# A change to a kernel

A Trainium2 kernel in raw Bass. Each change is traced through the code before it is run; then its result is given, and at the end why.

## The inputs

From the reference program:

~~~python
kernel_name = 'mk_conv_attn_hybrid_d2_conv_nchw256_r2_8558f2'
~~~

The reference program's inputs, by name, type and shape:

~~~text
x: float32 [8, 128, 32, 32]
L0_conv_dw_w: float32 [128, 1, 3, 3]
L0_conv_dw_b: float32 [128]
L0_conv_om_w: float32 [216, 128]
L0_conv_om_b: float32 [216]
L0_conv_vp_w: float32 [128, 128]
L0_conv_vp_b: float32 [128]
L0_conv_op_w: float32 [128, 128]
L1_attn_Wq: float32 [128, 256]
L1_attn_bq: float32 [256]
L1_attn_Wk: float32 [128, 256]
L1_attn_bk: float32 [256]
L1_attn_Wv: float32 [128, 128]
L1_attn_bv: float32 [128]
L1_attn_Wo: float32 [128, 128]
L1_attn_bo: float32 [128]
L1_attn_rel_bias: float32 [8, 65]
L1_attn_ln1_g: float32 [128]
L1_attn_ln1_b: float32 [128]
L1_attn_W_lin: float32 [128, 128]
L1_attn_b_lin: float32 [128]
L1_attn_ln2_g: float32 [128]
L1_attn_ln2_b: float32 [128]
L1_ffn_Wr: float32 [128, 8]
L1_ffn_br: float32 [8]
L1_ffn_ln_g: float32 [8, 128]
L1_ffn_ln_b: float32 [8, 128]
L1_ffn_W1: float32 [8, 128, 512]
L1_ffn_b1: float32 [8, 512]
L1_ffn_W2: float32 [8, 512, 128]
L1_ffn_b2: float32 [8, 128]
~~~

## The kernel

This version passes the check below. Parts that the changes do not touch are left out, as marked.

~~~python
from contextlib import ExitStack
import concourse.bass as bass
from concourse import mybir
ALU = mybir.AluOpType
ACT = mybir.ActivationFunctionType
AX = mybir.AxisListType
F32 = mybir.dt.float32
I32 = mybir.dt.int32
BF16 = mybir.dt.bfloat16
U32 = mybir.dt.uint32
P = 128
IMAGES, SIDE = 8, 32
PIX = SIDE * SIDE
TOK = IMAGES * PIX
CH = 512
HALF = SIDE // 2
NCH = TOK // CH
TPC = CH // P
GROUPS, CG, K = 8, 16, 9
GK = GROUPS * K
WIN5 = 25
PAD3, PAD5 = SIDE + 2, SIDE + 4
HEADS, DK, DV = 8, 32, 16
REACH = 32
QB = 32
QW = QB + 2 * REACH
UB = 4
EXPERTS, HID = 8, 512
HC = HID // P
NEG = -1e9
REGION = TOK + P
BLOCKS = 2 * TOK // P + EXPERTS
# ... lines 33 to 35 left out
ROW = P + 4
NBX = 8
EPS = 1e-5
def sb(nc, st, name, shape, dt=F32):
    return st.enter_context(nc.sbuf_tensor(name, shape, dt))
def ps(nc, st, name, shape=(P, CH), dt=F32):
    return st.enter_context(nc.psum_tensor(name, list(shape), dt))
def sem(nc, st, name):
    return st.enter_context(nc.semaphore(name))
def front(nc, d, X, VP, OM, flag):
    with ExitStack() as st:
        ident = sb(nc, st, "f_ident", [P, P])
# ... lines 48 to 69 left out
        PT = 3
# ... lines 71 to 78 left out
        cleared = sem(nc, st, "f_cleared")
# ... lines 80 to 99 left out
        with nc.Block() as block:
# ... lines 101 to 139 left out
            def _(dve):
# ... lines 141 to 144 left out
                for n in range(IMAGES):
                    dve.wait_ge(x_in[n // 2], 32)
                    for h in range(2):
                        last = dve.bn_stats(stats[:, n, h, :], X[:, n * PIX + h * CH:n * PIX + (h + 1) * CH])
                    last.then_inc(folded, 1)
                for n in range(IMAGES):
                    dve.wait_ge(folded, n + 1)
                    last = dve.bn_aggr(mv[:, n, :], stats[:, n, :, :])
# ... lines 153 to 167 left out
                def taps(n, j):
# ... lines 169 to 171 left out
                    for k in range(PT, K):
                        for h in range(2):
                            out = omin[j][:, h * CH:(h + 1) * CH].rearrange("p (a b) -> p a b", a=HALF)
                            src = xnp[j][:, k // 3 + h * HALF:k // 3 + (h + 1) * HALF, k % 3:k % 3 + SIDE]
                            if k == PT:
                                dve.wait_ge(dw_done, n * 2 + h + 1)
                                before = p_dw[h][:].rearrange("p (a b) -> p a b", a=HALF)
                            else:
                                dve.wait_ge(tap_done, n * TD + 2 * (k - PT - 1) + h + 1)
                                before = out
# ... lines 182 to 207 left out
            def _(pe):
# ... lines 209 to 217 left out
                def offsets(n, j):
                    if not isinstance(n, int) or n:
                        pe.wait_ge(om_out, n * 4)
                    for q in range(4):
                        pe.wait_ge(tap_done, n * TD + (TD - 1 + q // 2))
                        for t in range(2):
                            last = pe.matmul(p_om[q][:, t * 3 * GK:(t + 1) * 3 * GK],
# ... lines 225 to 227 left out
                def image(n, j):
# ... lines 229 to 235 left out
                    for h in range(2):
                        if not isinstance(n, int) or n:
                            pe.wait_ge(tap_done, n * TD - TD + h + 1)
                        for k in range(PT):
                            last = pe.matmul(p_dw[h][:], diag[k][:],
# ... lines 241 to 250 left out
def sample_fast(nc, d, X, VP, OM):
    ROWS = 3 * GROUPS * 5
    pool_taps = (1, 5, 8, 12, 15, 19, 22)
    dve_taps = [t for t in range(WIN5) if t not in pool_taps]
    TAPS = dict(a=dve_taps[1::2], b=dve_taps[0::2], c=pool_taps)
    kind = {t: k for k in TAPS for t in TAPS[k]}
# ... lines 257 to 261 left out
    with ExitStack() as st:
        ident = sb(nc, st, "s_ident", [P, P], BF16)
# ... lines 264 to 267 left out
        MY = sb(nc, st, "s_MY", [P, 3, TPC, GK])
        PR = sb(nc, st, "s_PR", [P, 3, 3, TPC, GK])
# ... lines 270 to 277 left out
        NB = 5
# ... lines 279 to 284 left out
        cleared = sem(nc, st, "s_cleared")
# ... lines 286 to 317 left out
        with nc.Block() as block:
# ... lines 319 to 325 left out
            def _(pool):
# ... lines 327 to 329 left out
                def chunk(c, j, n):
                    for t in range(WIN5):
                        if kind[t] == "b" and t != TAPS["b"][0]:
                            b = TAPS["b"].index(t)
                            pool.wait_ge(mul, c * ND + dve_taps.index(t) + 1)
                            if b == 1:
                                if not known(c) or c >= 2:
                                    pool.wait_ge(outp, c - 1)
                                before = prod_b[0][:]
                            else:
                                pool.wait_ge(summed, c * (NBT - 1) + b - 1)
                                before = acc[j][:]
# ... lines 342 to 405 left out
            def _(dve):
                flat = "p r t k -> p r (t k)"
                WEIGHT_STEPS = 17
                def weights(c, k):
# ... lines 410 to 421 left out
                    elif k < 6:
                        if k == 3:
                            dve.wait_ge(step, b + 3)
                        for r, q, op in (((0, 2, ALU.max), (1, 2, ALU.max)), ((2, 2, ALU.max), (0, 0, ALU.min)),
                                         ((1, 0, ALU.min), (2, 0, ALU.min)))[k - 3]:
                            ins = dve.scalar_tensor_tensor(PR[:, r, q], ox, 0.0, MY[:, r], op, ALU.mult)
# ... lines 428 to 459 left out
                def multiply(c, n, h, t):
# ... lines 461 to 473 left out
                    dve.tensor_tensor(out[:].rearrange("p (a b) -> p a b", a=HALF),
                                      p_bc[t % NB][:].rearrange("p (a b) -> p a b", a=HALF),
                                      window(n, h, t), ALU.mult).then_inc(mul, 1)
# ... lines 477 to 503 left out
            def _(pe):
                pe.wait_ge(cast, 2)
                def turn(c, r):
                    if r == 0:
                        pe.wait_ge(low, c + 1)
                    if not known(c) or c * 3 + r:
                        pe.wait_ge(stored, c * 3 + r)
                    for q in range(2 * r, min(2 * r + 2, 5)):
                        for t in range(TPC):
                            last = pe.transpose(p_tr[0:ROWS, q % 2, t * P:(t + 1) * P],
                                                parts[:, t, q].rearrange("p a b -> p (a b)"), ident[:])
                    last.then_inc(turned, 1)
# ... lines 516 to 567 left out
def sample_general(nc, d, X, VP, OM, flag):
    TPI = PIX // P
    with ExitStack() as st:
        ident = sb(nc, st, "g_ident", [P, P])
# ... lines 572 to 579 left out
        AGT = sb(nc, st, "g_AGT", [P, TPI, P])
        VC = sb(nc, st, "g_VC", [P, PIX])
        VT = sb(nc, st, "g_VT", [P, TPI, P])
        S = sb(nc, st, "g_S", [P, P])
        ST = sb(nc, st, "g_ST", [P, P])
        p_tr = [ps(nc, st, f"g_ptr{i}") for i in range(2)]
        p_s = ps(nc, st, "g_ps", (P, P))
# ... lines 587 to 605 left out
        with nc.Block() as block:
            @block.sync
            def _(sp):
                far = sp.value_load(flag[0:1, 0:1])
                with sp.If(far > 0):
                    for n in range(IMAGES):
                        sp.dma_start(X[:, n * PIX:(n + 1) * PIX], d["x"][n]).then_inc(w_in, 16)
                    for dst, src in ((ident, "c_ident"), (opT, "op_wT"), (pix, "c_pixel"), (kern, "c_kernel"),
                                     (line, "c_line")):
                        sp.dma_start(dst[:], d[src]).then_inc(w_in, 16)
                sp.nop()
            @block.vector
            def _(dve):
                far = dve.value_load(flag[0:1, 0:1])
                with dve.If(far > 0):
                    dve.wait_ge(w_in, 16 * (IMAGES + 5))
                    with dve.Fori(0, IMAGES) as n:
# ... lines 623 to 626 left out
                        with dve.Fori(0, TPI) as t:
# ... lines 628 to 641 left out
                            dve.tensor_tensor(
                                W[0][:], W[0][:], OM[:, bass.ds(c, 1), 2 * GK:3 * GK]
                                .rearrange("p o k -> p k o").to_broadcast([P, GK, SIDE]),
                                ALU.mult).then_inc(part, 1)
                            with dve.Fori(0, GROUPS) as g:
                                cg = c * GROUPS + g
                                dve.wait_ge(turned, cg * 2)
                                for k in range(K):
# ... lines 650 to 654 left out
                                    dve.tensor_tensor(out, wy, wx, ALU.mult).then_inc(part, 1)
# ... lines 656 to 662 left out
                            dve.tensor_copy(S[:], p_s[:]).then_inc(sout, 1)
# ... lines 664 to 670 left out
            def _(act):
                far = act.value_load(flag[0:1, 0:1])
                with act.If(far > 0):
                    with act.Fori(0, IMAGES) as n:
                        for h in range(2):
                            act.wait_ge(vturn, n + 1)
                            act.activation(VT[:, h * 4:h * 4 + 4].rearrange("p m c -> p (m c)"), p_tr[h][:],
                                           ACT.Copy).then_inc(vout, 1)
                        with act.Fori(0, TPI) as t:
# ... lines 680 to 686 left out
                            with act.Fori(0, GROUPS) as g:
                                cg = c * GROUPS + g
                                act.wait_ge(applied, cg)
                                for h in range(2):
                                    act.wait_ge(turned, cg * 2 + h + 1)
                                    act.activation(AGT[:, h * 4:h * 4 + 4].rearrange("p m c -> p (m c)"),
                                                   p_tr[h][:], ACT.Copy).then_inc(moved, 1)
                act.nop()
            @block.tensor
            def _(pe):
                far = pe.value_load(flag[0:1, 0:1])
                with pe.If(far > 0):
                    pe.wait_ge(w_in, 16 * (IMAGES + 5))
                    with pe.Fori(0, IMAGES) as n:
                        pe.wait_ge(image, n + 1)
                        pe.wait_ge(moved, n * (TPI * (2 + 2 * GROUPS)))
                        for m in range(TPI):
                            last = pe.transpose(p_tr[m // 4][:, (m % 4) * P:(m % 4 + 1) * P],
                                                VC[:, m * P:(m + 1) * P], ident[:])
                        last.then_inc(vturn, 1)
                        with pe.Fori(0, TPI) as t:
                            c = n * TPI + t
                            with pe.Fori(0, GROUPS) as g:
# ... lines 710 to 713 left out
                                for m in range(TPI):
                                    last = pe.transpose(p_tr[m // 4][:, (m % 4) * P:(m % 4 + 1) * P],
                                                        AG[:, m * P:(m + 1) * P], ident[:])
                                    if m % 4 == 3:
                                        last.then_inc(turned, 1)
                                pe.wait_ge(moved, c * (2 + 2 * GROUPS) + 2 + 2 * g + 2)
                                for m in range(TPI):
                                    last = pe.matmul(p_s[:, bass.ds(g * CG, CG)], AGT[:, m, :],
                                                     VT[:, m, bass.ds(g * CG, CG)],
                                                     start=(m == 0), stop=(m == TPI - 1))
                                last.then_inc(applied, 1)
                            pe.wait_ge(sout, c + 1)
                            pe.transpose(p_st[:], S[:], ident[:]).then_inc(sturn, 1)
# ... lines 727 to 746 left out
        self.ident = sb(nc, st, "k_ident", [P, P])
        self.eps = sb(nc, st, "k_eps", [P, 1])
def token_norm(nc, d, X, XA, const):
    LAGS = 1
    with ExitStack() as st:
        center, ones, eps = const.center, const.ones, const.eps
        sq = [sb(nc, st, f"n_sq{k}", [P, CH]) for k in range(4)]
        p_c = [ps(nc, st, f"n_pc{k}") for k in range(4)]
        p_v = [ps(nc, st, f"n_pv{k}") for k in range(4)]
        w_in = sem(nc, st, "n_w_in")
        cleared = sem(nc, st, "n_cleared")
# ... lines 758 to 762 left out
        with nc.Block() as block:
            @block.sync
            def _(sp):
                for dst, src in ((center, "c_center"), (ones, "c_ones"), (const.ident, "c_ident")):
                    sp.dma_start(dst[:], d[src]).then_inc(w_in, 16)
            @block.gpsimd
            def _(pool):
                nc.gpsimd.memset(eps[:], EPS).then_inc(cleared, 1)
                nc.gpsimd.memset(XA[:, :, 0:REACH], 0.0).then_inc(cleared, 1)
                nc.gpsimd.memset(XA[:, :, REACH + PIX:], 0.0).then_inc(cleared, 1)
# ... lines 773 to 787 left out
            def _(act):
                act.preload_act_table_set("natural_log_exp_and_others")
                act.wait_ge(cleared, 3)
                def step(s, k, h):
# ... lines 792 to 796 left out
                    if within(s - 1):
                        b = (k - 1) % 4
                        act.wait_ge(varied, s)
                        act.activation(sq[b][:], p_v[b][:], ACT.Ln, bias=eps[:]).then_inc(inverted, 1)
# ... lines 801 to 804 left out
            def _(dve):
                with dve.Fori(0, NCH // 4) as i:
                    for k in range(4):
                        c = i * 4 + k
                        dve.wait_ge(inverted, c * 2 + 2)
                        off = REACH + (k % 2) * CH
                        dve.tensor_tensor(XA[:, bass.ds(i * 2 + k // 2, 1), off:off + CH]
                                          .rearrange("p o w -> p (o w)"), p_c[k][:], sq[k][:],
                                          ALU.mult).then_inc(written, 1)
def attention(nc, d, XA, const):
    PADA = PIX + 2 * REACH
    VW = DV + 1
    NU = TOK // (UB * QB)
# ... lines 818 to 824 stand in the diff
        wq = sb(nc, st, "a_wq", [P, 2, P])
        wk = sb(nc, st, "a_wk", [P, 2, P])
        wv = sb(nc, st, "a_wv", [P, P])
        wo = sb(nc, st, "a_wo", [P, P])
        bq = sb(nc, st, "a_bq", [P, 2])
# ... lines 830 to 838 stand in the diff
        PT = [sb(nc, st, f"a_PT{b}", [QW, NT, P]) for b in range(2)]
        nm = sb(nc, st, "a_nm", [P, 2, NT])
# ... lines 841 to 851 stand in the diff
        cleared = sem(nc, st, "a_cleared")
        staged = sem(nc, st, "a_staged")
        made = sem(nc, st, "a_made")
        act_took = sem(nc, st, "a_act_took")
        dve_took = sem(nc, st, "a_dve_took")
        scored = sem(nc, st, "a_scored")
        biased = sem(nc, st, "a_biased")
        maxed = sem(nc, st, "a_maxed")
        powered = sem(nc, st, "a_powered")
        turned = sem(nc, st, "a_turned")
        pt_dve = sem(nc, st, "a_pt_dve")
        pt_act = sem(nc, st, "a_pt_act")
        mixed = sem(nc, st, "a_mixed")
        scaled = sem(nc, st, "a_scaled")
        oturned = sem(nc, st, "a_oturned")
        ostored = sem(nc, st, "a_ostored")
        NW = 8
        LEAD = [(0, "q", 0, 0), (0, "q", 1, 0), (0, "k", 0, 0), (0, "k", 1, 0), (0, "v", 0, 0), (0, "v", 1, 0),
                (0, "v", 2, 0), (0, "v", 3, 0), (0, "k", 0, 1), (0, "k", 1, 1)]
        def plan(s):
            known = isinstance(s, int)
            ahead, keys, out = not known or s + 1 < NS, not known or s + 2 < NS, not known or s > 0
            return ([(0, "q", m, s + 1) for m in range(2)] * ahead + [(1, "k", m, s + 2) for m in range(2)] * keys
                    + [(2, "v", m, s + 1) for m in range(2)] * ahead + [(2, "o", 0, s - 1)] * out
                    + [(3, "v", m, s + 1) for m in range(2, 4)] * ahead)
        PER = len(plan(1))
        FIRST = len(LEAD) + len(plan(0))
        def start(s):
            if not isinstance(s, int) or 0 < s <= NS - 2:
                return s * PER + (FIRST - PER), s * (PER - 2) + (FIRST - 4 - (PER - 2)), s * 2 + 2
            kinds = [x[1] for x in LEAD + [y for h in range(s) for y in plan(h)]]
            return len(kinds), len(kinds) - kinds.count("q"), kinds.count("q")
        def numbered(s, unit=None):
            lead = isinstance(s, int) and s < 0
            items = LEAD if lead else plan(s)
            n0, d0, a0 = (0, 0, 0) if lead else start(s)
            if lead:
                before = []
            elif isinstance(s, int) and s == 0:
                before = [x[1] for x in LEAD]
            else:
                prev = plan(s - 1)
                before = [x[1] for x in prev] if len(prev) >= 3 else [x[1] for x in plan(s - 2) + prev]
            kinds = before + [x[1] for x in items]
            listed = []
            for i, item in enumerate(items):
                bank = (n0 + i) % 3 if isinstance(n0, int) else (FIRST + i) % 3
                here = [x[1] for x in items[:i]]
                at = len(before) + i - 3
                need = None
                if at >= 0:
                    q = kinds[at] == "q"
                    tail = kinds[at + 1:len(before) + i]
                    back = tail.count("q") if q else len(tail) - tail.count("q")
                    now = (a0 + here.count("q")) if q else (d0 + len(here) - here.count("q"))
                    need = (act_took if q else dve_took, now - back)
                if unit is None or item[0] == unit:
                    listed.append((item, n0 + i, bank, need))
            return listed
        def halves(eng, body):
            for s in range(2):
                body(s, s)
            with eng.Fori(0, (NS - 4) // 4) as i:
                for k in range(4):
                    body(i * 4 + (k + 2), (k + 2) % 4, i * 2 + (k + 2) // 2)
            for s in range(NS - 2, NS):
                body(s, s % 4)
        with nc.Block() as block:
            @block.sync
            def _(sp):
                for dst, src in ((wq, "wq"), (wk, "wk"), (wv, "wv"), (wo, "wo"), (bq, "bq"),
                                 (bk, "bk"), (bo, "bo")):
# ... lines 924 to 961 stand in the diff
                        pe.wait_ge(*need)
                    out = p_m[bank]
                    if kind in "qk":
                        w = wq if kind == "q" else wk
                        n, h = (img[kind] if img else (s // 2, s % 2))
                        src = XA[:, bass.ds(n, 1), REACH + h * CH:REACH + (h + 1) * CH] \
                            .rearrange("p o w -> p (o w)")
                        last = pe.matmul(out[:], w[:, m, :], src, start=True, stop=True)
                    elif kind == "v":
                        pe.wait_ge(staged, s + 1)
                        j = img["ring"] if img else s % 2
                        for b in range(UB):
                            at = (m * UB + b) * QB
                            last = pe.matmul(out[0:QW, b * P:(b + 1) * P], XS[j][:, at:at + QW], wv[:],
                                             start=True, stop=True)
                    else:
                        pe.wait_ge(ostored, (s + 1) * US)
                        j = (img["ring"] if img else s % 2)
                        last = pe.matmul(out[:], wo[:], OT[j][:], start=True, stop=True)
                    last.then_inc(made, 1)
                def scores(t, place, u, lead):
                    j, kj, hf = place % 2, (place // 2) % 2, place % 2
                    if lead:
                        pe.wait_ge(act_took, lead[0])
# ... lines 986 to 999 stand in the diff
                        for k in range(NT // 2):
                            o = b * (NT // 2) + k
# ... lines 1002 to 1008 stand in the diff
                    pe.wait_ge(pt_dve, t + 1)
                    pe.wait_ge(pt_act, t + 1)
                    if not isinstance(t, int) or t:
                        pe.wait_ge(scaled, t * 2)
                        pe.wait_ge(ostored, t)
                    for o in range(HEADS):
# ... lines 1015 to 1021 stand in the diff
                    pe.wait_ge(scaled, t * 2 + 2)
                    if not isinstance(t, int) or t:
                        pe.wait_ge(ostored, t)
                    pe.transpose(p_o[:, HEADS * VW:HEADS * VW + P], O[u % 2][:], ident[:])\
                      .then_inc(oturned, 1)
                for x in numbered(-1):
                    product(*x)
                scores(0, 0, 0, (2, 8))
                def body(s, place, n=None):
                    loop = n is not None
                    known = isinstance(s, int)
                    if loop:
                        img = dict(q=(n + (place % 2), (place + 1) % 2), k=(n + 1, place % 2))
                    for u in range(US):
                        t = s * US + u
                        if not known or t + 1 < NU:
                            nxt = (u + 1) // US
                            lead = None
                            if nxt:
                                _, dn, an = start(s)
                                lead = (an + 2, dn + (2 if not known or s + 2 < NS else 0))
                            scores(t + 1, (place + nxt) % 4, (u + 1) % US, lead)
                        if not known or t >= 2:
                            turn_out(t - 2, u)
                        due = numbered(s, u)
                        for k, x in enumerate(due):
                            if k == 1:
                                turn(t, u)
                            if loop:
                                ring = (place + 1) % 2
                                product(*x, img=dict(img, ring=ring))
                            else:
                                product(*x)
                        if len(due) < 2:
                            turn(t, u)
                        if not known or t >= 1:
                            if u == 1:
                                pe.wait_ge(dve_took, start(s)[1])
                            mix(t - 1, place if u else (place - 1) % 4, (u - 1) % US)
                halves(pe, body)
                turn_out(NU - 2, US)
                mix(NU - 1, (NS - 1) % 4, US - 1)
                turn_out(NU - 1, US + 1)
                n_all = start(NS)
                product((0, "o", 0, NS - 1), n_all[0], n_all[0] % 3, (dve_took, n_all[1]))
# ... lines 1067 to 1082 stand in the diff
                        act.activation(E[u % 2][:, o, :], E[u % 2][:, o, :], ACT.Exp,
                                       bias=nm[:, u % 2, o:o + 1]).then_inc(powered, 1)
                def copy_pt(t, u):
# ... lines 1086 to 1092 stand in the diff
                                   p_o[:, HEADS * VW:HEADS * VW + P], ACT.Copy).then_inc(ostored, 1)
                for x in numbered(-1):
                    if x[0][1] == "q":
                        take(*x, 0)
                exps(0, 0)
                def body(s, place, n=None):
                    known = isinstance(s, int)
                    for u in range(US):
                        t = s * US + u
                        if not known or t >= 2:
                            copy_out(t - 2, place if u >= 2 else (place - 1) % 4, (u - 2) % US)
                        for x in numbered(s, u):
                            if x[0][1] == "q":
                                take(*x, (place + 1) % 2)
                        if not known or t + 1 < NU:
                            exps(t + 1, u + 1)
                        copy_pt(t, u)
                halves(act, body)
                copy_out(NU - 2, (NS - 1) % 4, US - 2)
                copy_out(NU - 1, (NS - 1) % 4, US - 1)
# ... lines 1113 to 1119 stand in the diff
                def take(item, number, bank, need, ring, kj, kh, n, h):
                    _, kind, m, s = item
                    dve.wait_ge(made, number + 1)
                    if kind == "k":
                        at = REACH + kh * CH
                        dve.tensor_scalar(KT[kj][:, m, at:at + CH], p_m[bank][:], bk[:, m:m + 1], None,
                                          ALU.add).then_inc(dve_took, 1)
                    elif kind == "v":
                        dve.tensor_tensor(V[ring][:, m * UB:(m + 1) * UB, :, 0:DV],
                                          p_m[bank][0:QW].rearrange("p (b h w) -> p b h w", b=UB, h=HEADS),
                                          bv[0:QW].rearrange("p (o h w) -> p o h w", o=1, h=HEADS)
                                          .to_broadcast([QW, UB, HEADS, DV]), ALU.add).then_inc(dve_took, 1)
                    else:
                        cols = XA[:, bass.ds(n, 1), REACH + h * CH:REACH + (h + 1) * CH] \
                            .rearrange("p o w -> p (o w)")
                        dve.scalar_tensor_tensor(cols, p_m[bank][:], bo[:], cols, ALU.add, ALU.add)\
                           .then_inc(dve_took, 1)
                def soft(t, place, u):
                    which = 0 if (place % 2, u) == (0, 0) else 2 if (place % 2, u) == (1, US - 1) else 1
                    dve.wait_ge(scored, t + 1)
# ... lines 1140 to 1148 stand in the diff
                       .then_inc(maxed, 1)
                def copy_pt(t, u):
# ... lines 1151 to 1157 stand in the diff
                        dve.wait_ge(oturned, t - 1)
                    po = p_o[:, 0:HEADS * VW].rearrange("p (h w) -> p h w", h=HEADS)
                    dve.reciprocal(rsum[:, u % 2, :], po[:, :, DV]).then_inc(scaled, 1)
                    dve.wait_ge(scaled, t * 2 + 1)
                    dve.tensor_tensor(O[u % 2][:].rearrange("p (h w) -> p h w", h=HEADS), po[:, :, 0:DV],
                                      rsum[:, u % 2, :].rearrange("p (h o) -> p h o", o=1)
                                      .to_broadcast([P, HEADS, DV]), ALU.mult).then_inc(scaled, 1)
                stage(0, 0, 0, 0)
                for x in numbered(-1):
                    if x[0][1] != "q":
                        take(*x, 0, 0, x[0][3], 0, 0)
                stage(1, 1, 0, 1)
                dve.wait_ge(masked, 5)
                soft(0, 0, 0)
                def body(s, place, n=None):
                    known = isinstance(s, int)
                    n_ = s // 2 if known else n
                    for u in range(US):
                        t = s * US + u
                        if not known or t + 1 < NU:
                            soft(t + 1, (place + (u + 1) // US) % 4, (u + 1) % US)
                        for x in numbered(s, u):
                            if x[0][1] != "q":
                                take(*x, (place + 1) % 2, (place // 2 + 1) % 2, place % 2,
                                     n_ if place % 2 else n_ - 1, (place + 1) % 2)
                        copy_pt(t, u)
                        if not known or t >= 1:
                            scale(t - 1, u - 1)
                        if u == US - 1 and (not known or s + 2 < NS):
                            stage(s + 2, place % 2, n_ + 1, place % 2)
                halves(dve, body)
                scale(NU - 1, US - 1)
                n_all = start(NS)
                take((0, "o", 0, NS - 1), n_all[0], n_all[0] % 3, None, 0, 0, 0, IMAGES - 1, 1)
def feed_forward(nc, d, X, XA, const):
    LAGS = 4
    with ExitStack() as st:
        center, ones, eps = const.center, const.ones, const.eps
        lin = sb(nc, st, "l_lin", [P, P])
        vec = sb(nc, st, "l_vec", [P, 5])
        g1, b1, bl, g2, b2 = (vec[:, k:k + 1] for k in range(5))
        blin = sb(nc, st, "l_blin", [P, 1])
        sq1 = [sb(nc, st, f"l_sq1{k}", [P, CH]) for k in range(2)]
        sq2 = [sb(nc, st, f"l_sq2{k}", [P, CH]) for k in range(2)]
# ... lines 1202 to 1204 left out
        p_c1 = [ps(nc, st, f"l_pc1{k}") for k in range(2)]
        p_c2 = [ps(nc, st, f"l_pc2{k}") for k in range(2)]
        p_v1 = ps(nc, st, "l_pv1")
        p_v2 = ps(nc, st, "l_pv2")
        p_l = ps(nc, st, "l_pl")
# ... lines 1210 to 1218 left out
        with nc.Block() as block:
            @block.sync
            def _(sp):
                for dst, src in ((lin, "w_lin"), (vec, "mid_vec")):
                    sp.dma_start(dst[:], d[src]).then_inc(w_in, 16)
            @block.tensor
            def _(pe):
# ... lines 1226 to 1228 left out
                def step(s, k, h):
# ... lines 1230 to 1255 left out
                    if within(c):
                        if some(c, 2):
                            pe.wait_ge(scaled[0], c - 1)
                        pe.matmul(p_c1[k][:], center[:],
                                  XA[:, bass.ds(h, 1), REACH + k * CH:REACH + (k + 1) * CH]
# ... lines 1261 to 1264 left out
            def _(act):
                act.preload_act_table_set("natural_log_exp_and_others")
                act.wait_ge(w_in, 32)
                def invert(c, which, p_v, sq):
                    act.wait_ge(varied[which], c + 1)
                    act.activation(sq[:], p_v[:], ACT.Ln, bias=eps[:]).then_inc(inverted[which], 1)
                    act.wait_ge(inverted[which], c * 2 + 1)
                    act.activation(sq[:], sq[:], ACT.Exp, scale=-0.5).then_inc(inverted[which], 1)
                def square(c, which, p_c, sq):
                    act.wait_ge(centered[which], c + 1)
                    if some(c, 2):
                        act.wait_ge(scaled[which], c - 1)
                    act.activation(sq[:], p_c[:], ACT.Square).then_inc(squared[which], 1)
                def step(s, k, h):
# ... lines 1279 to 1283 left out
                    if within(c):
# ... lines 1285 to 1289 left out
                        act.activation(y[k][:], p_l[:], ACT.Relu, bias=blin[:]).then_inc(clipped, 1)
# ... lines 1291 to 1296 left out
            def _(dve):
# ... lines 1298 to 1300 left out
                def step(s, k, h):
# ... lines 1302 to 1315 left out
                    if within(c):
# ... lines 1317 to 1319 left out
                        dve.scalar_tensor_tensor(xs[1 - k][:], p_c1[1 - k][:], g1, sq1[1 - k][:],
                                                 ALU.mult, ALU.mult).then_inc(scaled[0], 1)
                skewed(dve, NCH, LAGS, step, 2, LAGS + 2)
def dispatch(nc, d, X, const, ew, table, slots):
    LAGS = 4
    NT = 2 * TPC
    GRP = NCH // 2
    NR = 21
    with ExitStack() as st:
        center, ones, ident, eps = const.center, const.ones, const.ident, const.eps
# ... lines 1330 to 1338 left out
        blk = sb(nc, st, "m_blk", [P, BLOCKS])
# ... lines 1340 to 1346 left out
        LT = sb(nc, st, "m_LT", [P, NT, EXPERTS])
# ... lines 1348 to 1354 left out
        both = sb(nc, st, "m_both", [P, NT, EXPERTS])
        cnt = sb(nc, st, "m_cnt", [P, 2, NT, EXPERTS])
        scan = [sb(nc, st, f"m_scan{k}", [P, NT, EXPERTS]) for k in range(2)]
        at = sb(nc, st, "m_at", [P, NT, EXPERTS])
# ... lines 1359 to 1372 left out
        p_t = ps(nc, st, "m_pt")
# ... lines 1374 to 1376 left out
        cleared = sem(nc, st, "m_cleared")
# ... lines 1378 to 1394 left out
        with nc.Block() as block:
            @block.sync
            def _(sp):
                for dst, src in ((wr, "wr"), (upper, "c_upper"), (full, "c_full"), (num, "c_number"), (region, "c_region"),
                                 (dest, "c_dest"), (pad, "c_pad"), (part, "c_partition"), (blk, "c_block"),
                                 (spare, "c_spare")):
                    sp.dma_start(dst[:], d[src]).then_inc(w_in, 16)
                sp.dma_start(br[:], d["br"].partition_broadcast(P)).then_inc(w_in, 16)
                for dst, src in ((ew.w1, "w1"), (ew.w2, "w2"), (ew.lng, "ln_g"),
                                 (ew.lnb, "ln_b"), (ew.b1, "b1")):
                    sp.dma_start(dst[:], d[src]).then_inc(ew_in, 16)
# ... lines 1406 to 1408 left out
            def _(pool):
                nc.gpsimd.memset(total[:], 0.0).then_inc(cleared, 1)
                for h in range(2):
                    for c in range(2):
                        nc.gpsimd.memset(pay[c][h][:, :, P:ROW], 0.0).then_inc(cleared, 1)
                tick = sb(nc, st, "m_tick", [1, 2])
                nc.gpsimd.memset(tick[:], 0.0).then_inc(cleared, 1)
                pool.wait_ge(cleared, 6)
# ... lines 1417 to 1439 left out
            def _(pe):
                def step(s, place, h):
                    k = place % 2
                    c = s - 4
                    if within(c):
# ... lines 1445 to 1447 left out
                        for t in range(TPC):
                            last = pe.transpose(p_t[:, t * P:(t + 1) * P], xn[k][:, t * P:(t + 1) * P],
                                                ident[:])
                        last.then_inc(turned, 1)
# ... lines 1452 to 1459 left out
                    if within(c):
# ... lines 1461 to 1471 left out
                        for t in range(TPC):
                            o = (k * TPC + t) * EXPERTS
                            last = pe.matmul(p_r[:, o:o + EXPERTS], y[k][:, t * P:(t + 1) * P], wr[:],
                                             start=True, stop=True)
                        last.then_inc(judged, 1)
# ... lines 1477 to 1498 left out
                for e in range(EXPERTS):
                    for q in range(HC):
                        last = pe.matmul(p_c1[0][:, e * HC + q:e * HC + q + 1], ew.w1[:, e, q * P:(q + 1) * P],
                                         ew.lnb[:, e:e + 1], start=True, stop=True)
                last.then_inc(counted, 1)
            @block.scalar
            def _(act):
                act.preload_act_table_set("natural_log_exp_and_others")
                act.wait_ge(cleared, 6)
                def invert(c, which, p_v, sq):
                    act.wait_ge(varied[which], c + 1)
                    act.activation(sq[:], p_v[:], ACT.Ln, bias=eps[:]).then_inc(inverted[which], 1)
                    act.wait_ge(inverted[which], c * 2 + 1)
                    act.activation(sq[:], sq[:], ACT.Exp, scale=-0.5).then_inc(inverted[which], 1)
                def square(c, which, p_c, sq):
                    act.wait_ge(centered[which], c + 1)
                    if some(c, 2):
                        act.wait_ge(scaled[which], c - 1)
                    act.activation(sq[:], p_c[:], ACT.Square).then_inc(squared[which], 1)
                def step(s, place, h):
                    k = place % 2
                    c = s - 4
                    if within(c):
                        if k == 0:
                            act.wait_ge(tops, h - 1)
                            act.activation(ex[:], dif[:], ACT.Exp).then_inc(power, 1)
                            if some(c, 4):
                                act.wait_ge(sent[place // 2], (h - 2 - place // 2) * (16 * NT))
# ... lines 1527 to 1541 left out
            def _(dve):
# ... lines 1543 to 1547 left out
                def choose(g):
# ... lines 1549 to 1551 left out
                    for t in range(NT):
                        ins = dve.max(top[:, t, :], LT[:, t, :])
# ... lines 1554 to 1556 left out
                    for t in range(NT):
                        ins = dve.max_index(idx[:, t, :], top[:, t, :], LT[:, t, :])
# ... lines 1559 to 1682 left out
def experts(nc, const, ew, table, slots, picks):
    with ExitStack() as st:
        ident, w1, w2, b1, b2 = const.ident, ew.w1, ew.w2, ew.b1, ew.b2
        rows = [sb(nc, st, f"e_rows{j}", [P, ROW]) for j in range(NBX)]
# ... lines 1687 to 1693 left out
        p_t = [ps(nc, st, f"e_pt{j}") for j in range(2)]
# ... lines 1695 to 1706 left out
        cleared = sem(nc, st, "e_cleared")
        ticked = sem(nc, st, "e_ticked")
        with nc.Block() as block:
# ... lines 1710 to 1738 left out
            def _(pe):
# ... lines 1740 to 1747 left out
                def turn_h(b, j):
                    pe.wait_ge(up_out, b + 1)
                    for q in range(HC):
                        last = pe.transpose(p_t[j % 2][:, q * P:(q + 1) * P], hp[j % 2][:, q * P:(q + 1) * P],
                                            ident[:])
                    last.then_inc(h_turned, 1)
                def second(b, j):
# ... lines 1755 to 1758 left out
                    for q in range(HC):
                        last = pe.matmul(p_y[j % 2][:, 0:P], hT[j % 2][:, q, :],
# ... lines 1761 to 1777 left out
            def _(act):
# ... lines 1779 to 1782 left out
                def gelus(b, j):
                    e = act.value_load(table[0:1, 1, bass.ds(b, 1)], min_val=0, max_val=EXPERTS - 1)
                    act.wait_ge(h_turned, b + 1)
                    for q in range(HC):
                        ins = act.activation(hT[j % 2][:, q, :], p_t[j % 2][:, q * P:(q + 1) * P], ACT.Gelu,
                                             bias=b1[:, bass.ds(e, 1), q:q + 1].rearrange("p o h -> p (o h)"))
# ... lines 1789 to 1826 left out
def combine(nc, const, ew, X, picks, out):
    NB = 3
    with ExitStack() as st:
        y = [[sb(nc, st, f"c_y{c}{j}", [P, TPC, P]) for j in range(NB)] for c in range(2)]
        o = [sb(nc, st, f"c_o{j}", [P, CH]) for j in range(NB)]
        p_t = [ps(nc, st, f"c_pt{j}") for j in range(NB)]
        y_in, stored, base = ew.loaded[:NB], ew.loaded[NB:2 * NB], 16 * (BLOCKS // NBX)
        both = sem(nc, st, "c_both")
        turned = sem(nc, st, "c_turned")
        added = sem(nc, st, "c_added")
        with nc.Block() as block:
# ... lines 1838 to 1861 left out
            def _(pe):
                for c in range(NCH):
# ... lines 1864 to 1867 left out
                    for t in range(TPC):
                        last = pe.transpose(p_t[j][:, t * P:(t + 1) * P], y[0][j][:, t, :], const.ident[:])
# ... lines 1870 to 1878 left out
def program(nc, d, out, dbg=None):
    with ExitStack() as st:
        X = sb(nc, st, "X", [P, TOK])
# ... lines 1882 to 1977 left out
~~~

## The check

Each version is built for the chip and then run in the instruction-level simulator with its race detector on. The run must end, and the outputs must be finite and agree with the reference within bounds. A version can fail by a data race, a semaphore race, a deadlock, NaN or inf, wrong values, a read of memory that it has not written, or a refusal by the build. The simulator fills memory that was never written with NaN and refuses most reads of bytes that still belong to an earlier tile.

## Change 1, to the kernel above

~~~diff
--- before.py
+++ after.py
@@ -818,7 +818,7 @@
     NS = 2 * IMAGES
     US = NU // NS
     NB = US * UB
-    NT = 2 * UB
+    NT = HEADS
     ROWS = CH + 2 * REACH
     with ExitStack() as st:
         ident = const.ident
@@ -830,9 +830,9 @@
         bk = sb(nc, st, "a_bk", [P, 2])
         bv = sb(nc, st, "a_bv", [P, P])
         bo = sb(nc, st, "a_bo", [P, 1])
-        bias = [sb(nc, st, f"a_bias{v}", [P, UB, 2, QW]) for v in range(3)]
+        bias = [sb(nc, st, f"a_bias{v}", [P, 4, 2, QW]) for v in range(3)]
         XS = [sb(nc, st, f"a_XS{j}", [P, ROWS]) for j in range(2)]
-        Q = [sb(nc, st, f"a_Q{j}", [P, 2, NB, 4, QB]) for j in range(2)]
+        Q = [sb(nc, st, f"a_Q{j}", [P, 2, CH]) for j in range(2)]
         KT = [sb(nc, st, f"a_KT{j}", [P, 2, PADA]) for j in range(2)]
         V = [sb(nc, st, f"a_V{j}", [QW, NB, HEADS, VW]) for j in range(2)]
         E = [sb(nc, st, f"a_E{b}", [P, NT, QW]) for b in range(2)]
@@ -841,11 +841,11 @@
         rsum = sb(nc, st, "a_rsum", [P, 2, HEADS])
         O = [sb(nc, st, f"a_O{b}", [P, P]) for b in range(2)]
         OT = [sb(nc, st, f"a_OT{j}", [P, CH]) for j in range(2)]
-        p_s = ps(nc, st, "a_ps", (P, 2, CH))
-        p_t = ps(nc, st, "a_pt", (P, 2, NT // 2, P))
+        p_s = ps(nc, st, "a_ps", (P, 4, CH))
+        p_t = p_s[:, :, 2 * QW:2 * QW + 2 * P]
         p_m = [ps(nc, st, f"a_pm{k}") for k in range(3)]
         p_o = ps(nc, st, "a_po")
-        toeplitz = nc.dram_tensor("toeplitz", [4, QB, 2, QW], F32, kind="Internal").ap()
+        toeplitz = nc.dram_tensor("toeplitz", [QB, 4, 2, QW], F32, kind="Internal").ap()
         w_in = sem(nc, st, "a_w_in")
         rel_in = sem(nc, st, "a_rel_in")
         masked = sem(nc, st, "a_masked")
@@ -924,38 +924,36 @@
                     sp.dma_start(dst[:], d[src]).then_inc(w_in, 16)
                 sp.dma_start(bv[:], d["bv"].partition_broadcast(P)).then_inc(w_in, 16)
                 sp.wait_ge(masked, 1)
-                flat = [[QB * 2 * QW, 4], [2 * QW + 1, QB], [1, 2 * REACH + 1]]
-                sp.dma_start(toeplitz.rearrange("r i h w -> (r i) (h w)"),
-                             bias[1][:, 0].rearrange("p h w -> p (h w)")).then_inc(rel_in, 16)
+                flat = [[8 * QW + 1, QB], [2 * QW, 4], [1, 2 * REACH + 1]]
+                sp.dma_start(toeplitz.rearrange("i r h w -> i (r h w)"),
+                             bias[1][0:QB].rearrange("p r h w -> p (r h w)")).then_inc(rel_in, 16)
                 sp.wait_ge(rel_in, 16)
                 for hh in range(2):
                     dst = bass.AP(toeplitz.tensor, hh * QW, flat)
                     src = bass.AP(d["rel_bias"].tensor, hh * 4 * (2 * REACH + 1),
-                                  [[2 * REACH + 1, 4], [0, QB], [1, 2 * REACH + 1]])
+                                  [[0, QB], [2 * REACH + 1, 4], [1, 2 * REACH + 1]])
                     sp.dma_start(dst, src).then_inc(rel_in, 16)
                 sp.wait_ge(rel_in, 48)
                 for c in range(UB):
-                    sp.dma_start(bias[1][:, c].rearrange("p h w -> p (h w)"),
-                                 toeplitz.rearrange("r i h w -> (r i) (h w)")).then_inc(rel_in, 16)
+                    sp.dma_start(bias[1][c * QB:(c + 1) * QB].rearrange("p r h w -> p (r h w)"),
+                                 toeplitz.rearrange("i r h w -> i (r h w)")).then_inc(rel_in, 16)
             @block.gpsimd
             def _(pool):
-                nc.gpsimd.memset(bias[1][:, 0], NEG).then_inc(masked, 1)
-                nc.gpsimd.memset(Q[0][:], 0.0).then_inc(cleared, 1)
+                nc.gpsimd.memset(bias[1][0:QB], NEG).then_inc(masked, 1)
                 for j in range(2):
                     nc.gpsimd.memset(KT[j][:, :, 0:REACH], 0.0).then_inc(cleared, 1)
                     nc.gpsimd.memset(KT[j][:, :, REACH + PIX:], 0.0).then_inc(cleared, 1)
                     nc.gpsimd.memset(V[j][:, :, :, DV:VW], 1.0).then_inc(cleared, 1)
-                nc.gpsimd.memset(Q[1][:], 0.0).then_inc(cleared, 1)
                 pool.wait_ge(rel_in, 16 * (3 + UB))
                 for v in (0, 2):
                     nc.gpsimd.tensor_copy(bias[v][:], bias[1][:]).then_inc(masked, 1)
                 pool.wait_ge(masked, 3)
-                nc.gpsimd.memset(bias[0][:, 0, :, 0:REACH], NEG).then_inc(masked, 1)
-                nc.gpsimd.memset(bias[2][:, UB - 1, :, QW - REACH:], NEG).then_inc(masked, 1)
+                nc.gpsimd.memset(bias[0][0:QB, :, :, 0:REACH], NEG).then_inc(masked, 1)
+                nc.gpsimd.memset(bias[2][(UB - 1) * QB:, :, :, QW - REACH:], NEG).then_inc(masked, 1)
             @block.tensor
             def _(pe):
                 pe.wait_ge(w_in, 16 * NW)
-                pe.wait_ge(cleared, 8)
+                pe.wait_ge(cleared, 6)
                 def product(item, number, bank, need, img=None):
                     _, kind, m, s = item
                     if need is not None:
@@ -986,14 +984,15 @@
                         pe.wait_ge(dve_took, lead[1])
                     if not isinstance(t, int) or t:
                         pe.wait_ge(biased, t)
-                    for c in range(UB):
-                        for hh in range(2):
-                            blk = u * UB + c
-                            at = hf * CH + blk * QB
-                            o = c * 2 + hh
-                            last = pe.matmul(p_s[:, o // 4, (o % 4) * QW:(o % 4 + 1) * QW],
-                                             Q[j][:, hh, blk].rearrange("p r q -> p (r q)"),
-                                             KT[kj][:, hh, at:at + QW], start=True, stop=True)
+                    pe.nop()
+                    for hh in range(2):
+                        for c in range(UB):
+                            for r in range(4):
+                                rows, blk = slice(r * DK, (r + 1) * DK), u * UB + c
+                                at = hf * CH + blk * QB
+                                last = pe.matmul(p_s[c * QB:(c + 1) * QB, r, hh * QW:(hh + 1) * QW],
+                                                 Q[j][rows, hh, blk * QB:(blk + 1) * QB],
+                                                 KT[kj][rows, hh, at:at + QW], start=True, stop=True)
                     last.then_inc(scored, 1)
                 def turn(t, u):
                     for b in range(2):
@@ -1002,7 +1001,8 @@
                             pe.wait_ge(powered, t * NT + o + 1)
                             if k == 0 and (not isinstance(t, int) or t):
                                 pe.wait_ge((pt_dve, pt_act)[b], t)
-                            last = pe.transpose(p_t[0:QW, b, k, :], E[u % 2][:, o, :], ident[:])
+                            last = pe.transpose(p_t[0:QW, o // 2, (o % 2) * P:(o % 2 + 1) * P],
+                                                E[u % 2][:, o, :], ident[:])
                         last.then_inc(turned, 1)
                 def mix(t, place, u):
                     j = place % 2
@@ -1015,7 +1015,7 @@
                         for c in range(UB):
                             hh, r = o // 4, o % 4
                             last = pe.matmul(p_o[c * QB:(c + 1) * QB, o * VW:(o + 1) * VW],
-                                             PT[u % 2][:, c * 2 + hh, r * QB:(r + 1) * QB],
+                                             PT[u % 2][:, r * 2 + hh, c * QB:(c + 1) * QB],
                                              V[j][:, u * UB + c, o, :], start=True, stop=True)
                     last.then_inc(mixed, 1)
                 def turn_out(t, u):
@@ -1067,16 +1067,12 @@
             @block.scalar
             def _(act):
                 act.wait_ge(w_in, 16 * NW)
-                act.wait_ge(cleared, 8)
+                act.wait_ge(cleared, 6)
                 def take(item, number, bank, need, ring):
                     m = item[2]
                     act.wait_ge(made, number + 1)
-                    for r in range(4):
-                        rows = slice(r * QB, (r + 1) * QB)
-                        ins = act.activation(Q[ring][rows, m, :, r, :],
-                                             p_m[bank][rows].rearrange("p (b q) -> p b q", q=QB),
-                                             ACT.Identity, bias=bq[rows, m:m + 1])
-                    ins.then_inc(act_took, 1)
+                    act.activation(Q[ring][:, m, :], p_m[bank][:], ACT.Identity, bias=bq[:, m:m + 1])\
+                       .then_inc(act_took, 1)
                 def exps(t, u):
                     act.wait_ge(maxed, t + 1)
                     for o in range(NT):
@@ -1086,7 +1082,8 @@
                     act.wait_ge(turned, t * 2 + 2)
                     if not isinstance(t, int) or t >= 2:
                         act.wait_ge(mixed, t - 1)
-                    act.activation(PT[u % 2][:, NT // 2:, :], p_t[0:QW, 1], ACT.Copy).then_inc(pt_act, 1)
+                    act.activation(PT[u % 2][:, NT // 2:, :].rearrange("p (r h) q -> p r (h q)", h=2),
+                                   p_t[0:QW, 2:4], ACT.Copy).then_inc(pt_act, 1)
                 def copy_out(t, place, u):
                     act.wait_ge(oturned, t + 1)
                     act.activation(OT[place % 2][:, u * P:(u + 1) * P],
@@ -1113,7 +1110,7 @@
             @block.vector
             def _(dve):
                 dve.wait_ge(w_in, 16 * NW)
-                dve.wait_ge(cleared, 8)
+                dve.wait_ge(cleared, 6)
                 def stage(s, ring, n, h):
                     dve.tensor_copy(XS[ring][:], XA[:, bass.ds(n, 1), h * CH:h * CH + ROWS]
                                     .rearrange("p o w -> p (o w)")).then_inc(staged, 1)
@@ -1140,9 +1137,9 @@
                     if not isinstance(t, int) or t >= 2:
                         dve.wait_ge(turned, (t - 1) * 2)
                     dve.scalar_tensor_tensor(
-                        E[u % 2][:].rearrange("p (b o) w -> p b (o w)", b=2),
-                        p_s[:, :, 0:NT // 2 * QW], float(DK) ** -0.5,
-                        bias[which][:].rearrange("p (b c) h w -> p b (c h w)", b=2), ALU.mult, ALU.add)\
+                        E[u % 2][:].rearrange("p (r h) w -> p r (h w)", h=2),
+                        p_s[:, :, 0:2 * QW], float(DK) ** -0.5,
+                        bias[which][:].rearrange("p r h w -> p r (h w)"), ALU.mult, ALU.add)\
                        .then_inc(biased, 1)
                     dve.wait_ge(biased, t + 1)
                     dve.tensor_reduce(nm[:, u % 2, :], E[u % 2][:], AX.X, ALU.max, negate=True)\
@@ -1151,7 +1148,8 @@
                     dve.wait_ge(turned, t * 2 + 1)
                     if not isinstance(t, int) or t >= 2:
                         dve.wait_ge(mixed, t - 1)
-                    dve.tensor_copy(PT[u % 2][:, 0:NT // 2, :], p_t[0:QW, 0]).then_inc(pt_dve, 1)
+                    dve.tensor_copy(PT[u % 2][:, 0:NT // 2, :].rearrange("p (r h) q -> p r (h q)", h=2),
+                                    p_t[0:QW, 0:2]).then_inc(pt_dve, 1)
                 def scale(t, u):
                     dve.wait_ge(mixed, t + 1)
                     if not isinstance(t, int) or t >= 2:
~~~

### Trace

1. The diff, hunk by hunk.
 - `NT = HEADS`: still 8.
 - `bias` becomes [P,4,2,QW], and `Q` becomes [P,2,CH].
 - `p_s` grows from 2 to 4 banks. `p_t` becomes a view of `p_s`, columns 192 to 447 of each bank. `toeplitz` becomes [QB,4,2,QW].
 - SP: new bias DMAs, same `rel_in` counts.
 - Pool: two Q memsets removed, and the masks move to partition slices.
 - PE: `cleared` 6; scores use 32-row tiles after a `pe.nop()`; `turn` and `mix` are re-indexed.
 - ACT: `take` becomes one activation, `copy_pt` reads banks 2 and 3.
 - DVE: `soft` reads all four banks, `copy_pt` reads banks 0 and 1.

2. Sizes. QW = 96, NU = 64, NS = 16, US = 4, NB = 16. PSUM banks are p_s 4, p_m 3 and p_o 1, which is 8. One bank of `p_s` holds scores in 0..191 and transposes in 192..447, below 512. Q shrinks, so SBUF is not at risk.

3. Counts. Does `cleared` reach 6? The loop runs `j` twice with three memsets, so yes. Removing the Q memsets leaves no unwritten Q bytes: `take` writes `Q[ring][:, m, :]` from all 512 columns for m = 0 and 1, and `scores` waits on `act_took`. `rel_in` is 16 + 32 + 64 = 112 = `16 * (3 + UB)`. `masked` goes 1, 3, 5, as DVE expects.

4. Bias addresses. A toeplitz row i holds 8*QW elements, with r stepping 2*QW and h stepping QW. `[8 * QW + 1, QB]` moves row i by i, and the last run ends at 31 + 64 = 95, inside 96. The source starts at head hh*4 and steps one head per r. The four loads fill partitions c*32..c*32+31, so bias is [(c i), r, hh, key]. First-block masking at partitions 0..31 and last-block masking at 96..127 match c = 0 and c = 3. These values close.

5. Are the score matmuls legal and right? Both operands start at partition r*32, and the output starts at c*32. The Trainium skill's tiling rules allow 0/32/64/96 for each, and warn that two row tiles must not write one bank at once. Here row tile r writes only bank r, so within `scores` the warning is met. Head hh*4+r lands in bank r, columns hh*96, and E index r*2+hh.

6. Transposes: o = 2r+hh goes to bank o//2, slot o%2. DVE copies banks 0 and 1 into PT 0..3, ACT banks 2 and 3 into PT 4..7. `mix` reads `PT[..., r * 2 + hh, c * QB:(c + 1) * QB]` with V head o = hh*4+r. Shapes are [96,2,256] on both sides of each copy. The mathematics closes.

7. Sharing of banks is the new element. Previously `p_t` had its own banks; now PE, DVE and ACT touch scores and transposes in the same four. Columns are disjoint, but the Trainium skill's PSUM page says two engines on one bank and quadrant collide even at disjoint columns, reads included. Each pair therefore needs an order.

8. Pair one: `turn(t)` (PE write) against `soft(t + 1)` (DVE read of banks 0..3). At t = 0, PE issues `scores(1)` after `biased` >= 1, then the first product, then `turn(0, 0)`. That product's need: n0 = 10, before = 10 kinds, at = 7, a "v"; back = 2, now = 8, so `dve_took` >= 6. All of these takes precede `soft(0)` on DVE. The turn waits only on `powered` >= 1 to 8 and, at t = 0, on no `pt_*`. `powered` 1 comes from `exps(0)`, which waits on `maxed` >= 1, set by `soft(0)`. Nothing there follows `soft(1)`, whose read of `p_s[:, :, 0:2 * QW]` begins once `scored` reaches 2.

9. Does timing plausibly separate them? `soft(1)` starts as `scores(1)` ends; it reads 768 PSUM elements per partition on DVE. PE meanwhile has one product, then writes bank 0. ACT produces `powered` 1 soon after `maxed` 1, about when `scores(1)` is running. An overlap is likely, and no wait forbids it.

10. Middle trip, t = 20. `turn(20)` waits on `powered` 161..168 and `pt_dve`, `pt_act` >= 20. `pt_dve` 20 is `copy_pt(19)`, which DVE issues before `soft(21)`. `biased` >= 22 would be the ordering value, and PE asks for it only at `scores(22)`, after the turn. The pair is still open.

11. Pair two: `copy_pt(t)` against `scores(t + 2)`. `scores(22)` waits on `biased` >= 22, from `soft(21)`. DVE's order in unit 20 is `soft(21)`, `copy_pt(20)`, so `biased` 22 precedes the copy. `mix(19)` between them waits on `pt_dve` >= 20, which is `copy_pt(19)`; `pt_dve` 21 is awaited only in `turn(21)` and `mix(20)`, after `scores(22)`. PE may write banks 0..3 while DVE reads 0 and 1 and ACT reads 2 and 3. Also open.

12. Pair three: `soft(22)` (DVE) against ACT `copy_pt(20)` on banks 2 and 3. `soft(22)` waits on `scored` 23 and `turned` >= 42, which is the end of `turn(20)`, not of ACT's copy. Two readers also collide. Within one unit `exps(t + 1)` precedes ACT's copy, so `soft(21)` against `copy_pt(20)` is ordered through `maxed`.

13. Does `pe.nop()` help? It carries no wait and is a sequencer instruction; it orders nothing against DVE or ACT. By contrast `mix` writes `p_o` only after `scaled` and `ostored`, where the columns ACT reads are disjoint from those `mix` writes: bank-level waits that `p_s` now lacks.

14. Deadlock: the set of waits is unchanged apart from `cleared` 6, and no new cycle appears. The last trip, t = 63, has no `scores(64)`, so only its pairs vanish.

15. Weighing. Layout, bias, counts and values all hold. The faults are the unordered same-bank accesses of steps 8, 11 and 12; the first that can be met is `turn(0)` against `soft(1)`. Their columns differ, so values would stay right if only bytes were compared, which is the remaining chance of a pass. The forecast is a PSUM bank conflict.

Verdict before the run: it fails with a data race (chance of passing: 14 in 100).

### Result

The version failed with a data race.

~~~text
PsumBankConflict: PSUM bank conflict (core 0): PE WRITE(a_ps) and the earlier DVE READ(a_ps) both use PSUM bank 0, partitions 0-31, and nothing orders them: the earlier instruction is DVE instruction #924 and engine PE is only synchronized with DVE instructions through #923.
Prior Instruction I-8809 : DVE TensorScalarPtr wait:S[a_scored]>=2 out=[dt.float32@a_E1_set:[[768, 128], [1, 768]]] in=[dt.float32@a_ps_set:[[2048, 128], [512, 4], [1, 192]], 0.1767766952966369, dt.float32@a_bias1_set:[[768, 128], [1, 768]]] op0=AluOpType.mult reverse0=False op1=AluOpType.add reverse1=False apply_transpose=False is_tensor_scalar_addr=False is_scalar_tensor_tensor=True is_tensor_tensor_scan=False negate_second_output=False  update:S[a_biased]++1
Current Instruction I-4467 :  PE Matmult wait:S[a_powered]>=1 out=[dt.float32@a_ps_set+192:[[2048, 96], [1, 128]]] in=[dt.float32@k_ident_set:[[128, 128], [1, 128]], dt.float32@a_E0_set:[[768, 128], [1, 96]]] start_tensor_calc=True stop_tensor_calc=True is_transpose=True tile_size=(128, 128) tile_position=(0, 0) 
~~~

## Trying a fix

Step 8: the Matmult waiting on `a_powered` >= 1 is `turn(0, 0)`, and DVE #924, waiting on `a_scored` >= 2, is `soft(1)`. `turn` needs `biased` >= t + 2. Steps 11 and 12 need `scores(t)` to await both `pt_*` counts at t - 1.

~~~diff
--- before.py
+++ after.py
@@ -985,4 +985,7 @@
                     if not isinstance(t, int) or t:
                         pe.wait_ge(biased, t)
+                    if not isinstance(t, int) or t >= 2:
+                        pe.wait_ge(pt_dve, t - 1)
+                        pe.wait_ge(pt_act, t - 1)
                     pe.nop()
                     for hh in range(2):
@@ -996,4 +999,6 @@
                     last.then_inc(scored, 1)
                 def turn(t, u):
+                    if not isinstance(t, int) or t + 1 < NU:
+                        pe.wait_ge(biased, t + 2)
                     for b in range(2):
                         for k in range(NT // 2):
~~~

`soft(t + 1)` needs only `scores(t + 1)` and `turn(t - 1)`, so `turn(t)` may await it. Both copies of t - 2 need nothing after `scores(t)`, and `soft(t)` inherits their order through `scored`. The guards skip t = 63 in `turn` and t < 2 in `scores`, so no cycle appears. Remaining risks are wrong values hidden until now and extra register expressions in the loop; both look small. Chance of passing: 88 in 100.

The patched version passed the check.

The run confirms that the added waits, taken together, clear the check without a deadlock; neither hunk was tested alone, and the patched version was not run on a chip. This is a cure, and it gives up overlap: `turn(t)` with `soft(t + 1)`, and `scores(t + 2)` with both copies of t. "needs only" is too narrow: on DVE `scale(t - 2)` comes first. With `r` outermost, `pt_act` could be awaited before bank 2.

## Why change 1 failed

The deciding rule, from the PSUM page of the Trainium skill, goes by bank and 32-partition quadrant, so disjoint columns do not help. The former kernel gave `p_t` two banks of its own, so its waits never had to order transposes or their copies against scores.

A chip could be harmed too: that page measures PE writes against VectorE reads as `PSUM_COLLISION` with wrong read data, if they overlap in time.

The trace in hindsight. The forecast of a PSUM bank conflict was right, and step 8 decided it.

Step 9 was a guess about timing; the check needs only the missing order. The result settles the doubt of step 15 about bytes: the check goes by bank.

Steps 11 and 12 name further pairs, `scores(22)` against `copy_pt(20)` and `soft(22)` against ACT's `copy_pt(20)`. The code supports both, but the failing run stopped before it could meet them. The patched version orders them along with the first pair, so its pass does not show that either would have been reported alone.

To carry over. When a PSUM tile is folded into unused columns of another tile's banks, list every pair of engines that now meets in a bank and quadrant and find the wait that orders each one; waits written for separate banks need not supply it.
